# A change to a kernel

A Trainium2 kernel in raw Bass. Each change is traced through the code before it is run; then its result is given, and at the end why.

## The inputs

From the reference program:

~~~python
kernel_name = 'mk_flamingo_gated_d2_seqx_r8_09ebe9'
~~~

The reference program's inputs, by name, type and shape:

~~~text
x: float32 [2, 512, 128]
ctx_1024: float32 [2, 77, 128]
mask_Bx1xSxS2_ik1: int32 [2, 1, 512, 77]
g_xattn: float32 [2]
g_ffn: float32 [2]
L0_xattn_Wq: float32 [128, 128]
L0_xattn_bq: float32 [128]
L0_xattn_Wk: float32 [128, 128]
L0_xattn_bk: float32 [128]
L0_xattn_Wv: float32 [128, 128]
L0_xattn_bv: float32 [128]
L0_xattn_Wo: float32 [128, 128]
L0_xattn_bo: float32 [128]
L0_ffn_router_w: float32 [128, 8]
L0_ffn_w1: float32 [8, 128, 512]
L0_ffn_b1: float32 [8, 512]
L0_ffn_w2: float32 [8, 512, 128]
L0_ffn_b2: float32 [8, 128]
L0_ffn_sw1: float32 [128, 512]
L0_ffn_sb1: float32 [512]
L0_ffn_sw2: float32 [512, 128]
L0_ffn_sb2: float32 [128]
L1_xattn_Wv: float32 [128, 128]
L1_xattn_Wk: float32 [128, 128]
L1_xattn_Wq: float32 [128, 128]
L1_xattn_Wo: float32 [128, 128]
L1_xattn_bo: float32 [128]
L1_ffn_router_prob: float32 [4, 256, 4]
L1_ffn_norm_w: float32 [128]
L1_ffn_norm_b: float32 [128]
L1_ffn_q_w: float32 [128, 128]
L1_ffn_q_b: float32 [128]
L1_ffn_k_w: float32 [128, 128]
L1_ffn_k_b: float32 [128]
L1_ffn_v_w: float32 [128, 128]
L1_ffn_v_b: float32 [128]
L1_ffn_o_w: float32 [128, 128]
L1_ffn_o_b: float32 [128]
~~~

## The kernel

This version passes the check below. Parts that the changes do not touch are left out, as marked.

~~~python
from contextlib import ExitStack
import numpy as np
import concourse.bass as bass
from concourse import mybir
F32 = mybir.dt.float32
BF16 = mybir.dt.bfloat16
I32 = mybir.dt.int32
U16 = mybir.dt.uint16
ALU = mybir.AluOpType
ACT = mybir.ActivationFunctionType
AX = mybir.AxisListType
P = 128
B = 2
S = 512
D = 128
NT = B * S // P
TB = S // P
H = 16
DH = D // H
NK = 77
E = 8
F = 512
FC = F // P
CAP = 320
SLOTS = E * CAP
ST = SLOTS // P
NTOK = B * S
ROW = D + 1
H2 = 8
DH2 = D // H2
EPS = 1e-5
SHARED_SCALE = 0.1
BIG = 0x7180
ONE = 0x3F80
NONE = 4096.0
FEPS = float(np.finfo(np.float32).eps)
MASKED_ROWS = NK + 3 * H
HEADS_OF = [H2 >> e for e in range(TB)]
NQ = [P * sum(h < n for n in HEADS_OF) for h in range(H2)]
QM2 = [(e, h) for e in range(TB) for h in range(HEADS_OF[e])]
D_BANKS = [[(0, 0)], [(1, 0), (5, 384)], [(2, 0), (6, 256)], [(3, 0), (7, 256)]]
D_WIDTH = 1792
P2AT = {0: 0, 1: 512, 5: 896, 2: 1024, 6: 1280, 3: 1408, 7: 1664}
P2H4 = TB * D_WIDTH
O_AT = [[(0, 0)], [(1, 0), (4, 3 * P)], [(2, 0), (5, 2 * P), (6, 3 * P)], [(3, 0), (7, 2 * P)]]
COLS = ["bqA", "bkA", "bqD", "bkD", "nw", "nb", "zero"] + [f"hm{i}" for i in range(4)] + ["hd0", "hd1"] + \
    [f"sb1_{c}" for c in range(FC)] + [f"b1_{k}" for k in range(E * FC)]
COL = {name: i for i, name in enumerate(COLS)}
NCOL = len(COLS)
PACK = [("ident", P), ("cols", NCOL), ("wkA", P), ("ctxT", B * NK),
# ... lines 51 to 58 left out
NPACK = _at
PACK_CUT = [0, PACK_AT["wqA"][0], PACK_AT["woA"][0], NPACK]
BPACK = [("ones", P), ("identb", P), ("big4", 4 * NK), ("selA", H * NK), ("selC", 4 * NK), ("selD", 2 * P), ("tri", P)]
# ... lines 62 to 65 left out
NBPACK = _at
BPACK_CUT = [0, BPACK_AT["selA"][0], NBPACK]
UNITS = [("A", 0), ("A", 1), ("C", 0), ("C", 1), ("D", 0), ("D", 1)]
UNIT = {u: i for i, u in enumerate(UNITS)}
LN = {(L, b): 2 * i + b for i, L in enumerate("ABCD") for b in range(B)}
WKB = 4
WARM_X = {("A", 0): 8, ("A", 1): 0, ("B", 0): 0, ("B", 1): 18, ("C", 0): 60, ("C", 1): 6, ("D", 0): 0, ("D", 1): 0}
def bank_jobs():
    jobs = []
    def add(who, *names):
        jobs.extend((name, who) for name in names)
    def mx(L, b, lo, hi):
        add("dve", *[("mx", L, b, n) for n in range(lo, hi)])
    add("act", ("k", "A"))
    add("dve", ("some", 0))
    add("act", ("xT", "A", 0))
    add("dve", ("some", 1), ("q", "A", 0))
    add("act", ("v", "A"))
    mx("A", 0, 0, 4)
    add("act", ("xT", "A", 1))
    mx("A", 0, 4, 8)
    add("dve", ("q", "A", 1))
    mx("A", 0, 8, 16)
    add("dve", ("nT", "A", 0))
    add("act", ("k", "C"), ("v", "C"))
    mx("A", 1, 0, 8)
    add("act", ("pv", "A", 0, 0))
    mx("A", 1, 8, 12)
    add("dve", ("tm", "A", 0, 0))
    mx("A", 1, 12, 16)
    add("dve", ("nT", "A", 1))
    add("act", ("pv", "A", 0, 1))
    add("dve", ("tm", "A", 0, 1))
    add("act", ("onT", "A", 0), ("pv", "A", 1, 0))
    add("dve", ("y", "A", 0), ("tm", "A", 1, 0))
    add("act", ("pv", "A", 1, 1), ("xT", "B", 0))
    add("dve", ("tm", "A", 1, 1))
    add("act", ("onT", "A", 1))
    add("dve", ("logits", 0), ("y", "A", 1))
    add("act", ("xT", "B", 1))
    add("dve", ("logits", 1), ("pos", 0), ("pos", 1), ("sh", 0), ("sh", 1))
    add("act", *[("xg", n) for n in range(ST // 4)])
    add("dve", *[("eo", i) for i in range(ST)])
    add("act", ("xT", "C", 0), ("q", "C", 0))
    mx("C", 0, 0, 4)
    add("act", ("xT", "C", 1))
    mx("C", 0, 4, 8)
    add("act", ("q", "C", 1))
    mx("C", 0, 8, 16)
    add("dve", ("nT", "C", 0))
    mx("C", 1, 0, 8)
    add("act", ("pv", "C", 0, 0))
    mx("C", 1, 8, 12)
    add("dve", ("tm", "C", 0, 0))
    mx("C", 1, 12, 16)
    add("dve", ("nT", "C", 1))
    add("act", ("pv", "C", 0, 1))
    add("dve", ("tm", "C", 0, 1))
    add("act", ("onT", "C", 0), ("pv", "C", 1, 0))
    add("dve", ("y", "C", 0), ("tm", "C", 1, 0))
    add("act", ("pv", "C", 1, 1), ("xT", "D", 0), ("q", "D", 0), ("k", "D", 0))
    add("dve", ("tm", "C", 1, 1))
    mx("D", 0, 0, 2)
    add("act", ("onT", "C", 1))
    mx("D", 0, 2, 4)
    add("dve", ("v", "D", 0), ("y", "C", 1))
    mx("D", 0, 4, 10)
    add("act", ("xT", "D", 1))
    mx("D", 0, 10, 15)
    add("dve", ("nT", "D", 0))
    add("act", ("h4", 0), ("q", "D", 1), ("k", "D", 1))
    add("dve", ("v", "D", 1))
    mx("D", 1, 0, 15)
    add("dve", ("nT", "D", 1))
    add("act", ("pv", "D", 0), ("h4", 1))
    add("dve", ("tm", "D", 0))
    add("act", ("pv", "D", 1))
    add("dve", ("onT", "D", 0), ("y", "D", 0), ("tm", "D", 1))
    add("act", ("onT", "D", 1))
    add("dve", ("y", "D", 1))
    return jobs
JOBS = bank_jobs()
JOB = {name: n for n, (name, _) in enumerate(JOBS)}
def taken(n):
    who = JOBS[n][1]
    return who, sum(1 for _, w in JOBS[:n + 1] if w == who)
def build(nc, a, out):
    with ExitStack() as ctx:
        def sb(name, shape, dt=F32):
            return ctx.enter_context(nc.sbuf_tensor(name, shape, dt))
        def sem(name):
            return ctx.enter_context(nc.semaphore(name))
        def dram(name, shape, dt):
            return nc.dram_tensor(name, shape, dt, kind="Internal").ap()
        ts = ctx.enter_context(nc.psum_tensor("ts", [P, 4, 512], F32))
        wk = ctx.enter_context(nc.psum_tensor("wk", [P, WKB, 512], F32))
        x = sb("x", [P, NT, D])
        xn = sb("xn", [P, NT, ROW])
        xb = sb("xb", [P, NT, D])
        xT = sb("xT", [P, NTOK])
        xTD = sb("xTD", [P, B, S])
        pk = sb("pk", [P, NPACK])
        bpk = sb("bpk", [P, NBPACK], U16)
        vrow = sb("vrow", [1, 2 * P])
        y12 = sb("y12", [P, 2, NT, D])
        y_flat = y12[:, :, :, :].rearrange("p c t d -> p (c t d)")
        maskT = y_flat[0:NK, 0:NTOK].bitcast(I32)
        maskn = y_flat[:, NTOK:NTOK + NT * NK].bitcast(I32).rearrange("p (t k) -> p t k", k=NK)
        mnegT = sb("mnegT", [NK, NTOK], BF16)
        nspA = sb("nspA", [P, NT, P], BF16)
        nsp = sb("nsp", [P, TB, P], BF16)
        nsT = [sb(f"nsT{b}", [P, S], BF16) for b in range(B)]
        nmx = sb("nmx", [P, TB, H])
        nmr = sb("nmr", [P, TB, H])
        someB = [sb(f"someB{b}", [P, S]) for b in range(B)]
        qT = [sb(f"qT{b}", [P, S]) for b in range(B)]
        kblk = {L: sb(f"kblk{L}", [P, B, 4, NK]) for L in "AC"}
        vst = {L: sb(f"vst{L}", [NK, 2 * B, 2, 4, 32]) for L in "AC"}
        hb = sb("hb", [P, 4])
        hbd = sb("hbd", [P, 2])
# ... lines 186 to 203 left out
        onT = [sb(f"onT{b}", [P, S]) for b in range(B)]
# ... lines 205 to 214 left out
        prs = [pr[i][:, :].rearrange("p (r j n) -> p r j n", r=4, j=4) for i in range(2)]
        def pack(name):
            lo, hi = PACK_AT[name]
            return pk[:, lo:hi]
        def bpack(name):
            lo, hi = BPACK_AT[name]
            return bpk[:, lo:hi].bitcast(BF16)
        def col(name):
            at = PACK_AT["cols"][0] + COL[name]
            return pk[:, at:at + 1]
        ident, identb, onesb = pack("ident"), bpack("identb"), bpack("ones")
        ctxT = pack("ctxT")
        selA = bpack("selA").rearrange("p (h k) -> p h k", h=H)
        selC = bpack("selC").rearrange("p (r k) -> p r k", r=4)
# ... lines 229 to 236 left out
        first = sb("first", [P, NT])
# ... lines 238 to 252 left out
        bpk_in = [sem(f"bpk_in{i}") for i in range(2)]
        moe_in = [sem(f"moe_in{i}") for i in range(3)]
        half_ready, vst_zero, nsp_zero, xTD_zero = sem("half_ready"), sem("vst_zero"), sem("nsp_zero"), sem("xTD_zero")
        vst2_zero, tok_ready = sem("vst2_zero"), sem("tok_ready")
        dve = sem("dve_chain")
        pol = sem("pool_chain")
        hb_ready, tg_ready, tgs_ready, bias_ready = sem("hb_ready"), sem("tg_ready"), sem("tgs_ready"), sem("bias_ready")
        mneg_ready, mnegn_ready = sem("mneg_ready"), sem("mnegn_ready")
        var_ready, rstd_ready, xn_ready, xb_ready = sem("var_ready"), sem("rstd_ready"), sem("xn_ready"), sem("xb_ready")
        job_mm, job_dve, job_act = sem("job_mm"), sem("job_dve"), sem("job_act")
        nsp_ready = sem("nsp_ready")
        s_mm, s_exp = sem("s_mm"), sem("s_exp")
        pv1_mm = sem("pv1_mm")
        x_moe = sem("x_moe")
        ex_ready, hot_ready, slot_ready, dst_ready = (sem(n) for n in ("ex_ready", "hot_ready", "slot_ready", "dst_ready"))
        hid_mm, hid_act = sem("hid_mm"), sem("hid_act")
        fill_src, fill_xs, fill_y, scat = (sem(n) for n in ("fill_src", "fill_xs", "fill_y", "scat"))
        xg_in = [sem(f"xg_in{n}") for n in range(ST // 4)]
        y_in = [sem(f"y_in{b}") for b in range(B)]
        y_scats = [sem(f"y_scat{i}") for i in range(4)]
        out_sem = sem("out_sem")
        def done(*name):
            who, value = taken(JOB[name])
            return (job_dve if who == "dve" else job_act), value
        def s_index(L, b, r):
            return 4 * UNIT[L, b] + r
        block = ctx.enter_context(nc.Block())
        @block.sync
        def _(sp):
            def load_pack(i):
                sl = slice(PACK_CUT[i], PACK_CUT[i + 1])
                sp.dma_start(pk[:, sl], a["pk"][:, sl]).then_inc(pk_in[i], 16)
            def load_bpack(i):
                sl = slice(BPACK_CUT[i], BPACK_CUT[i + 1])
                sp.dma_start(bpk[:, sl], a["bpk"][:, sl]).then_inc(bpk_in[i], 16)
            load_pack(0)
            sp.dma_start(x[:, 0:TB, :], a["x"][:, 0:TB, :]).then_inc(x_in[0], 16)
            load_pack(1)
            sp.dma_start(x[:, TB:NT, :], a["x"][:, TB:NT, :]).then_inc(x_in[1], 16)
            load_bpack(1)
            load_pack(2)
            sp.dma_start(rw[:, :], a["rw"]).then_inc(moe_in[0], 16)
            sp.dma_start(sw1[:, :], a["sw1"]).then_inc(moe_in[0], 16)
            sp.dma_start(sw2[:, :, :], a["sw2"]).then_inc(moe_in[0], 16)
            for e in range(0, E, 2):
                sp.dma_start(w1[:, e:e + 2, :], a["w1"][:, e:e + 2, :]).then_inc(moe_in[1], 16)
                sp.dma_start(w2[:, e:e + 2, :, :], a["w2"][:, e:e + 2, :, :]).then_inc(moe_in[2], 16)
            sp.dma_start(b2[:, :, :], a["b2"]).then_inc(moe_in[2], 16)
            sp.wait_ge(fill_src, 1)
            sp.dma_start(xs_d.rearrange("(i p) r -> p i r", p=P), fill[:, :].unsqueeze(1).broadcast_to([P, ST, ROW])).then_inc(fill_xs, 16)
            sp.dma_start(y_d.rearrange("(c t p) d -> p (c t) d", p=P, t=NT), fill[:, 0:D].unsqueeze(1).broadcast_to([P, 2 * NT, D])).then_inc(fill_y, 16)
            sp.wait_ge(scat, 16 * 2 * NT)
            xs_v = xs_d.rearrange("(i p) r -> p i r", p=P)
            for n in range(ST // 4):
                sp.dma_start(xg[:, 4 * n:4 * n + 4, :], xs_v[:, 4 * n:4 * n + 4, :]).then_inc(xg_in[n], 16)
            for i in range(4):
                sp.wait_ge(y_scats[i], 16 * (ST // 4))
            y_v = y_d.rearrange("(c t p) d -> p c t d", p=P, t=NT)
            for b in range(B):
                for c in range(2):
                    t = slice(TB * b, TB * b + TB)
                    sp.dma_start(y12[:, c, t, :], y_v[:, c, t, :]).then_inc(y_in[b], 16)
            for b in range(B):
                sp.wait_ge(*done("y", "D", b))
                sp.dma_start(out[:, TB * b:TB * b + TB, :], xb[:, TB * b:TB * b + TB, :]).then_inc(out_sem, 16)
            sp.wait_ge(out_sem, 32)
        @block.gpsimd
        def _(pool):
            n_own = [0]
            def own(ins):
                n_own[0] += 1
                ins.then_inc(pol, 1)
                pool.wait_ge(pol, n_own[0])
            def zero_values(L):
                own(pool.memset(vst[L][:, :, :, :, :], 0.0))
                for m in range(2):
                    pool.memset(vst[L][:, :, m, :, 16 * m + DH:16 * m + DH + 1], 1.0).then_inc(vst_zero, 1)
            def pow_rstd(L, b):
                n = 2 if L == "D" else 1
                pool.wait_ge(var_ready, LN[L, b] + 1)
                pool.tensor_tensor(rstd[:, b, 0:n, :], ve[:, b, 0:n, :],
                                   half[:, 0:n * TB].rearrange("p (n t) -> p n t", n=n), ALU.pow).then_inc(rstd_ready, 1)
# ... lines 335 to 350 left out
            BIAS = {"boA": (0, tg[:, 0:1]), "sb2": (1, tgs[:, 0:1]), "boC": (2, tg[:, 1:2]), "obD": (3, tg[:, 3:4])}
# ... lines 352 to 354 left out
            def x_bias(L, b, i, x_ready, value):
                pool.wait_ge(x_ready, value)
                t = slice(TB * b, TB * b + TB)
                pool.tensor_tensor(xb[:, t, :], x[:, t, :], bias[:, i, :].unsqueeze(1).broadcast_to([P, TB, D]),
                                   ALU.add).then_inc(xb_ready, 1)
# ... lines 360 to 365 left out
            for c in range(2):
                pool.wait_ge(slot_ready, c + 1)
                for t in range(NT):
                    pool.indirect_dma_start(xs_d, bass.IndirectOffsetOnAxis(ap=slot_i[:, c, t:t + 1], axis=0),
                                            xn[:, t, :], None, bounds_check=SLOTS - 1, oob_is_err=False).then_inc(scat, 16)
            pool.wait_ge(dst_ready, 1)
            pool.wait_ge(fill_y, 16)
            for i in range(ST):
                pool.wait_ge(*done("eo", i))
                pool.indirect_dma_start(y_d, bass.IndirectOffsetOnAxis(ap=dst_i[:, i:i + 1], axis=0),
                                        ostage[:, i % 4, :], None, bounds_check=2 * NTOK - 1, oob_is_err=False).then_inc(y_scats[i % 4], 16)
            for b in range(B):
                pow_rstd("C", b)
            for b in range(B):
                x_bias("C", b, 2, x_moe, b + 1)
            pool.wait_ge(job_mm, JOB["eo", ST - 1] + 1)
            own(pool.memset(vst2, 0.0))
            pool.memset(vst2[:, :, :, :, DH2:DH2 + 1], 1.0).then_inc(vst2_zero, 1)
# ... lines 384 to 397 left out
        def _(pe):
            seen = [0]
            def bank(*name):
                n = JOB[name]
                assert n == seen[0], (name, JOBS[seen[0]])
                seen[0] += 1
                if n >= WKB:
                    who, value = taken(n - WKB)
                    pe.wait_ge(job_dve if who == "dve" else job_act, value)
                return wk[:, n % WKB, :]
            def keep_warm(w, n):
                for _ in range(n):
                    pe.matmul(w, onesb, bpk[:, 0:S].bitcast(BF16), start=True, stop=True)
            def after(*name):
                pe.wait_ge(*done(*name))
            def columns(L, b):
                return xTD[:, b, :] if L == "D" else xT[:, S * b:S * b + S]
            def transposes_x(L, b):
                w = bank("xT", L, b)
                keep_warm(w, WARM_X[L, b])
                for t in range(TB):
                    pe.wait_ge(xn_ready, TB * LN[L, b] + t + 1)
                    m = pe.transpose(w[:, P * t:P * t + P], xn[:, TB * b + t, 0:D], ident)
                m.then_inc(job_mm, 1)
            def project(name, L, b):
                w = bank(name, L, b)
                after("xT", L, b)
                if name == "v":
                    for t in range(TB):
                        m = pe.matmul(w[:, P * t:P * t + P], columns(L, b)[:, P * t:P * t + P], pack("wvD"), start=True, stop=True)
                else:
                    m = pe.matmul(w, pack(f"w{name}{L}"), columns(L, b), start=True, stop=True)
                m.then_inc(job_mm, 1)
            def context_keys(L):
                w = bank("k", L)
                pe.matmul(w[:, 0:B * NK], pack(f"wk{L}"), ctxT, start=True, stop=True).then_inc(job_mm, 1)
            def context_values(L):
                w = bank("v", L)
                for b in range(B):
                    m = pe.matmul(w[0:NK, P * b:P * b + P], ctxT[:, NK * b:NK * b + NK], pack(f"wv{L}"),
                                  start=True, stop=(L == "C"))
                    if L == "A":
                        m = pe.matmul(w[0:NK, P * b:P * b + P], vrow[0:1, P:P + NK], vrow[0:1, 0:P], start=False, stop=True)
                m.then_inc(job_mm, 1)
            def any_kept(b):
                w = bank("some", b)
                pe.wait_ge(mneg_ready, b + 1)
                pe.matmul(w, onesb[0:NK, :], mnegT[:, S * b:S * b + S], start=True, stop=True).then_inc(job_mm, 1)
            def maxima(L, b, lo, hi):
                if lo == 0:
# ... lines 448 to 450 left out
                for pair in pairs:
# ... lines 452 to 458 left out
                    for n in pair:
# ... lines 460 to 464 left out
                        else:
                            t, j = n // 4, n % 4
                            m = pe.matmul(banks[n][:, 0:4 * NK], qT[b][32 * j:32 * j + 32, P * t:P * t + P],
                                          kblk[L][32 * j:32 * j + 32, b, :, :].rearrange("p i k -> p (i k)"),
                                          start=(L == "C"), stop=True, skip_group_check=True)
                        m.then_inc(job_mm, 1)
            def transposes_max(L, b):
                w = bank("nT", L, b)
                keep_warm(w, 8)
                w = w.bitcast(BF16)
                pe.wait_ge(nsp_ready, UNIT[L, b] + 1)
                rows = MASKED_ROWS if L == "A" else P
                if L == "A":
                    pe.wait_ge(mnegn_ready, 1)
                for t in range(TB):
                    src = nspA[:, TB * b + t, 0:rows] if L == "A" else nsp[:, t, :]
                    m = pe.transpose(w[0:rows, P * t:P * t + P], src, identb)
                m.then_inc(job_mm, 1)
            def scores(L, b, r):
                n = s_index(L, b, r)
                if r == 0:
                    after("nT", L, b)
                    if (L, b) == ("C", 0):
                        pe.wait_ge(hid_act, 2 * FC + FC * E)
                if n > 0:
                    pe.wait_ge(s_exp, 2 * n)
                if L == "D":
                    for j in range(4):
                        for i, (h, at) in enumerate(D_BANKS[j]):
                            pe.matmul(ts[:, j, at:at + NQ[h]], kd[32 * j:32 * j + 32, b, h // 4, P * r:P * r + P],
                                      qT[b][32 * j:32 * j + 32, 0:NQ[h]], start=(i == 0), stop=False, skip_group_check=True)
                    for j in range(4):
                        for h, at in D_BANKS[j]:
                            m = pe.matmul(ts[:, j, at:at + NQ[h]], selD[32 * j:32 * j + 32, h // 4, :],
                                          nsT[b][32 * j:32 * j + 32, 0:NQ[h]], start=False, stop=True, skip_group_check=True)
                        if j % 2 == 1:
                            m.then_inc(s_mm, 1)
                    return
                for j in range(4):
                    pe.matmul(ts[0:NK, j, :], kblk[L][32 * j:32 * j + 32, b, r, :], qT[b][32 * j:32 * j + 32, :], start=True, stop=False)
                for j in range(4):
                    if L == "A":
                        m = pe.matmul(ts[0:NK, j, :], selA[0:MASKED_ROWS, 4 * j + r, :], nsT[b][0:MASKED_ROWS, :], start=False, stop=True)
                    else:
                        m = pe.matmul(ts[0:NK, j, :], selC[32 * j:32 * j + 32, r, :], nsT[b][32 * j:32 * j + 32, :], start=False, stop=True)
                    if j % 2 == 1:
                        m.then_inc(s_mm, 1)
            def scores_h4(b):
                w = bank("h4", b)
                after("nT", "D", b)
                for kt in range(TB):
                    pe.matmul(w[:, P * kt:P * kt + P], kd[0:32, b, 1, P * kt:P * kt + P], qT[b][0:32, 0:P],
                              start=(kt == 0), stop=False, skip_group_check=True)
                pe.matmul(w.rearrange("p (k q) -> p k q", k=TB), selD[0:32, 1, :], nsT[b][0:32, 0:P].unsqueeze(1).broadcast_to([32, TB, P]),
                          start=False, stop=True, skip_group_check=True).then_inc(job_mm, 1)
            def values(L, b, k):
                w = bank("pv", L, b, k)
                if (b, k) == (0, 0):
                    after("v", L)
                pe.wait_ge(s_exp, 2 * (s_index(L, b, 2 * k + 1) + 1))
                for r in (2 * k, 2 * k + 1):
                    for j in range(4):
                        m = pe.matmul(w[32 * j:32 * j + 32, :], vst[L][:, 2 * b + k, r % 2, j, :], prs[UNIT[L, b] % 2][0:NK, r, j, :],
                                      start=(r % 2 == 0), stop=(r % 2 == 1), skip_group_check=True)
                m.then_inc(job_mm, 1)
            def values_d(w, b, kt):
                pe.wait_ge(s_exp, 2 * (s_index("D", b, kt) + 1))
                if kt == 0:
                    after("v", "D", b)
                    after("h4", b)
                p2 = pr[UNIT["D", b] % 2]
                for i in range(3):
                    for j in range(4):
                        if i < len(O_AT[j]):
                            h, at = O_AT[j][i]
                            src = P2H4 + P * kt if h == 4 else D_WIDTH * kt + P2AT[h]
                            m = pe.matmul(w[32 * j:32 * j + 32, at:at + NQ[h]], vst2[:, b, kt, h, :], p2[:, src:src + NQ[h]],
                                          start=(kt == 0 and i == 0), stop=(kt == TB - 1), skip_group_check=True)
                return m
            def token_major(L, b, k):
                w = bank("tm", L, b, k)
                after("pv", L, b, k)
                for t in range(TB):
                    m = pe.transpose(w[:, P * t:P * t + P], oT[b][:, k, P * t:P * t + P], ident)
                m.then_inc(job_mm, 1)
            def channel_major(L, b):
                w = bank("onT", L, b)
                after("tm", L, b, 1)
                for t in range(TB):
                    m = pe.transpose(w[:, P * t:P * t + P], on[b][:, t, :], ident)
                m.then_inc(job_mm, 1)
            def project_out(L, b):
                w = bank("y", L, b)
                after("onT", L, b)
                for t in range(TB):
                    m = pe.matmul(w[:, P * t:P * t + P], onT[b][:, P * t:P * t + P], pack(f"wo{L}"), start=True, stop=True)
                m.then_inc(job_mm, 1)
            def token_major_d(b):
                w = bank("tm", "D", b)
                after("pv", "D", b)
                for t in range(TB):
                    n = P if t < TB - 1 else 96
                    m = pe.transpose(w[:, P * t:P * t + n], oT[b][0:n, 0, P * t:P * t + P], ident[0:n, 0:n])
                m.then_inc(job_mm, 1)
            def channel_major_d(b):
                w = bank("onT", "D", b)
                after("tm", "D", b)
                for e in range(TB):
                    n = D >> e
                    m = pe.transpose(w[0:n, P * e:P * e + P], on[b][:, e, 0:n], ident)
                m.then_inc(job_mm, 1)
            def project_out_d(b):
                w = bank("y", "D", b)
                after("onT", "D", b)
                for e in range(TB):
                    n = D >> e
                    m = pe.matmul(w[:, P * e:P * e + n], onT[b][0:n, P * e:P * e + P], pack("woD")[0:n, 0:n], start=True, stop=True)
                m.then_inc(job_mm, 1)
            def logits(b):
                w = bank("logits", b)
                after("xT", "B", b)
                if b == 0:
                    pe.wait_ge(moe_in[0], 48)
                for t in range(TB):
                    m = pe.matmul(w[:, E * t:E * t + E], xT[:, S * b + P * t:S * b + P * t + P], rw[:, :], start=True, stop=True)
                m.then_inc(job_mm, 1)
            def positions(c):
                w = bank("pos", c)
                pe.wait_ge(hot_ready, c + 1)
                chosen = hotb[:, c, :, :].rearrange("p t e -> p (t e)")
                wv = w[:, 0:NT * E].rearrange("p (t e) -> p t e", t=NT)
                pe.matmul(w[:, 0:NT * E], bpack("tri"), chosen, start=True, stop=False, skip_group_check=True)
                for t in range(NT - 1):
                    m = pe.matmul(wv[:, t + 1:, :], onesb, hotb[:, c, t, :].unsqueeze(1).broadcast_to([P, NT - 1 - t, E]),
                                  start=False, stop=(c == 1 and t == NT - 2), skip_group_check=True)
                if c == 0:
                    m = pe.matmul(w[:, NT * E:2 * NT * E], onesb, chosen, start=False, stop=True, skip_group_check=True)
                m.then_inc(job_mm, 1)
            def hidden(n, lhs, rhs, width):
                if n >= 4:
                    pe.wait_ge(hid_act, n - 3)
                elif n == 0:
                    pe.wait_ge(s_exp, 2 * (s_index("A", 1, 3) + 1))
                pe.matmul(ts[:, n % 4, 0:width], lhs, rhs, start=True, stop=True).then_inc(hid_mm, 1)
            def shared_out(b):
                w = bank("sh", b)
                pe.wait_ge(hid_act, 2 * FC)
                for t in range(TB):
                    for c in range(FC):
                        m = pe.matmul(w[:, P * t:P * t + P], hs[:, c, S * b + P * t:S * b + P * t + P], sw2[:, c, :],
                                      start=(c == 0), stop=(c == FC - 1))
                m.then_inc(job_mm, 1)
            def gathered(n):
                w = bank("xg", n)
                if n == 0:
                    keep_warm(w, 40)
                pe.wait_ge(xg_in[n], 16)
                for j in range(4):
                    m = pe.transpose(w[:, P * j:P * j + P], xg[:, 4 * n + j, 0:D], ident)
                m.then_inc(job_mm, 1)
            def expert_hidden(e):
                if e == 0:
                    pe.wait_ge(moe_in[1], 16 * (E // 2))
                after("xg", (CAP * (e + 1) - 1) // 512)
                for c in range(FC):
                    hidden(2 * FC + FC * e + c, w1[:, e, P * c:P * c + P], xgT[:, CAP * e:CAP * e + CAP], CAP)
            def expert_out(i):
                w = bank("eo", i)
                k, r = 2 * (i // 5), i % 5
                pieces = {0: [(k, 0, P, 0)], 1: [(k, P, P, 0)], 2: [(k, 2 * P, 64, 0), (k + 1, 0, 64, 64)],
                          3: [(k + 1, 64, P, 0)], 4: [(k + 1, 64 + P, P, 0)]}[r]
                for e, s0, m_, p0 in pieces:
                    pe.wait_ge(hid_act, 2 * FC + FC * e + FC)
                    for c in range(FC):
                        m = pe.matmul(w[p0:p0 + m_, 0:D], he[:, e % 3, c, s0:s0 + m_], w2[:, e, c, :],
                                      start=(c == 0), stop=(c == FC - 1))
                m.then_inc(job_mm, 1)
            pe.wait_ge(pk_in[0], 16)
            context_keys("A")
            pe.wait_ge(bpk_in[0], 16)
            any_kept(0)
            transposes_x("A", 0)
            any_kept(1)
            pe.wait_ge(pk_in[1], 16)
            project("q", "A", 0)
            pe.wait_ge(vrow_in, 16)
            context_values("A")
            maxima("A", 0, 0, 4)
            transposes_x("A", 1)
            maxima("A", 0, 4, 8)
            project("q", "A", 1)
            maxima("A", 0, 8, 16)
            transposes_max("A", 0)
            pe.wait_ge(pk_in[2], 16)
            context_keys("C")
            context_values("C")
            pe.wait_ge(bpk_in[1], 16)
            def first_unit(L):
                scores(L, 0, 0)
                maxima(L, 1, 0, 4)
                scores(L, 0, 1)
                maxima(L, 1, 4, 8)
                scores(L, 0, 2)
                values(L, 0, 0)
                maxima(L, 1, 8, 12)
                scores(L, 0, 3)
                token_major(L, 0, 0)
                maxima(L, 1, 12, 16)
                transposes_max(L, 1)
                values(L, 0, 1)
            def second_unit(L):
                scores(L, 1, 0)
                token_major(L, 0, 1)
                scores(L, 1, 1)
                channel_major(L, 0)
                scores(L, 1, 2)
                values(L, 1, 0)
                project_out(L, 0)
                scores(L, 1, 3)
                token_major(L, 1, 0)
                values(L, 1, 1)
            first_unit("A")
            second_unit("A")
            transposes_x("B", 0)
            token_major("A", 1, 1)
            channel_major("A", 1)
            logits(0)
            project_out("A", 1)
            transposes_x("B", 1)
            logits(1)
            for c in range(FC):
                for b in range(B):
                    hidden(2 * c + b, sw1[:, P * c:P * c + P], xT[:, S * b:S * b + S], S)
                if c < 2:
                    positions(c)
            shared_out(0)
            shared_out(1)
            for n in range(ST // 4):
                gathered(n)
            expert_hidden(0)
            pe.wait_ge(moe_in[2], 16 * (E // 2 + 1))
            for e in range(E):
                if e + 1 < E:
                    expert_hidden(e + 1)
                for i in ((5 * (e // 2), 5 * (e // 2) + 1) if e % 2 == 0 else (5 * (e // 2) + 2, 5 * (e // 2) + 3, 5 * (e // 2) + 4)):
                    expert_out(i)
            transposes_x("C", 0)
# ... lines 712 to 746 left out
            for kt in range(TB):
                m = values_d(w, 0, kt)
            m.then_inc(job_mm, 1)
            scores_h4(1)
            scores("D", 1, 0)
            token_major_d(0)
            scores("D", 1, 1)
            w = bank("pv", "D", 1)
            values_d(w, 1, 0).then_inc(job_mm, 1)
            channel_major_d(0)
            scores("D", 1, 2)
# ... lines 758 to 766 left out
        def _(act):
            def job(*name):
                n = JOB[name]
                act.wait_ge(job_mm, n + 1)
                return wk[:, n % WKB, :]
            def copy_out(dst, *name):
                act.activation(dst, job(*name), ACT.Copy).then_inc(job_act, 1)
            def take_xT(L, b):
                if L != "D":
                    copy_out(xT[:, S * b:S * b + S], "xT", L, b)
                    return
                w = job("xT", L, b)
                act.wait_ge(xTD_zero, b + 1)
                for t in range(TB):
                    n = D >> t
                    m = act.activation(xTD[0:n, b, P * t:P * t + P], w[0:n, P * t:P * t + P], ACT.Identity,
                                       scale=col("nw")[0:n], bias=col("nb")[0:n])
                m.then_inc(job_act, 1)
            def take_context_keys(L):
                w = job("k", L)[:, 0:B * NK].rearrange("p (b k) -> p b k", b=B)
                if L == "A":
                    act.wait_ge(hb_ready, 1)
                for i in range(4):
                    m = act.activation(kblk[L][:, :, i, :], w, ACT.Identity, scale=col(f"hm{i}"),
                                       bias=hb[:, i:i + 1] if L == "A" else col("zero"))
                m.then_inc(job_act, 1)
            def take_context_values(L):
                act.wait_ge(vst_zero, 2 if L == "A" else 4)
                w = job("v", L)[0:NK, 0:2 * D].rearrange("p (c m j d) -> p c m j d", c=2 * B, m=2, j=4)
                for m_ in range(2):
                    m = act.activation(vst[L][:, :, m_, :, 16 * m_:16 * m_ + DH], w[:, :, m_, :, :], ACT.Copy)
                m.then_inc(job_act, 1)
            def take_k2(b):
                w = job("k", "D", b)
                if b == 0:
                    act.wait_ge(hb_ready, 2)
                for v in range(2):
                    m = act.activation(kd[:, b, v, :], w, ACT.Identity, scale=col(f"hd{v}"), bias=hbd[:, v:v + 1])
                m.then_inc(job_act, 1)
            def exps(L, b, r):
                n = s_index(L, b, r)
                u = UNIT[L, b] % 2
                for i in range(2):
                    act.wait_ge(s_mm, 2 * n + i + 1)
                    if L != "D":
                        m = act.activation(prs[u][0:NK, r, 2 * i:2 * i + 2, :], ts[0:NK, 2 * i:2 * i + 2, :], ACT.Exp)
                    elif i == 0:
                        m = act.activation(pr[u][:, D_WIDTH * r:D_WIDTH * r + 1024].rearrange("p (c n) -> p c n", c=2), ts[:, 0:2, :], ACT.Exp)
                    else:
                        m = act.activation(pr[u][:, D_WIDTH * r + 1024:D_WIDTH * r + D_WIDTH].rearrange("p (c n) -> p c n", c=2),
                                           ts[:, 2:4, 0:384], ACT.Exp)
                    m.then_inc(s_exp, 1)
            def exp_h4(b):
                act.activation(pr[UNIT["D", b] % 2][:, P2H4:P2H4 + S], job("h4", b), ACT.Exp).then_inc(job_act, 1)
            act.dma_start(maskT, a["maskT"]).then_inc(mask_in, 16)
            sl = slice(BPACK_CUT[0], BPACK_CUT[1])
            act.dma_start(bpk[:, sl], a["bpk"][:, sl]).then_inc(bpk_in[0], 16)
            act.dma_start(vrow[:, :], a["vrow"]).then_inc(vrow_in, 16)
            act.dma_start(maskn, a["maskn"]).then_inc(maskn_in, 16)
            take_context_keys("A")
            take_xT("A", 0)
            act.wait_ge(pk_in[1], 16)
            act.activation(tg[:, :], pack("gates"), ACT.Tanh).then_inc(tg_ready, 1)
            take_context_values("A")
            take_xT("A", 1)
            take_context_keys("C")
            take_context_values("C")
            def attention(L):
                exps(L, 0, 0)
                exps(L, 0, 1)
                exps(L, 0, 2)
                copy_out(oT[0][:, 0, :], "pv", L, 0, 0)
                exps(L, 0, 3)
                copy_out(oT[0][:, 1, :], "pv", L, 0, 1)
                exps(L, 1, 0)
                exps(L, 1, 1)
                copy_out(onT[0][:, :], "onT", L, 0)
                exps(L, 1, 2)
                copy_out(oT[1][:, 0, :], "pv", L, 1, 0)
                exps(L, 1, 3)
                copy_out(oT[1][:, 1, :], "pv", L, 1, 1)
            attention("A")
            take_xT("B", 0)
            copy_out(onT[1][:, :], "onT", "A", 1)
            take_xT("B", 1)
            act.wait_ge(*done("logits", 1))
            act.activation(gates[:, :, :], lg[:, :, :], ACT.Exp).then_inc(ex_ready, 1)
            for n in range(2 * FC):
                c, b = n // 2, n % 2
                act.wait_ge(hid_mm, n + 1)
                act.activation(hs[:, c, S * b:S * b + S], ts[:, n % 4, :], ACT.Silu, bias=col(f"sb1_{c}")).then_inc(hid_act, 1)
            for n in range(ST // 4):
                copy_out(xgT[:, 512 * n:512 * n + 512], "xg", n)
            for e in range(E):
                if e >= 3:
                    last = 5 * ((e - 3) // 2) + (2 if (e - 3) % 2 == 0 else 4)
                    act.wait_ge(job_mm, JOB["eo", last] + 1)
                for c in range(FC):
                    n = 2 * FC + FC * e + c
                    act.wait_ge(hid_mm, n + 1)
                    act.activation(he[:, e % 3, c, :], ts[:, n % 4, 0:CAP], ACT.Silu, bias=col(f"b1_{FC * e + c}")).then_inc(hid_act, 1)
            for b in range(B):
                take_xT("C", b)
                copy_out(qT[b][:, :], "q", "C", b)
            attention("C")
            def take_q2(b):
                act.activation(qT[b][:, :], job("q", "D", b), ACT.Identity, bias=col("bqD")).then_inc(job_act, 1)
            take_xT("D", 0)
            take_q2(0)
            take_k2(0)
            copy_out(onT[1][:, :], "onT", "C", 1)
            take_xT("D", 1)
            exp_h4(0)
            exps("D", 0, 0)
            take_q2(1)
            take_k2(1)
# ... lines 883 to 891 left out
            act.activation(oT[1][:, 0, 0:3 * P], w[:, 0:3 * P], ACT.Copy)
            act.activation(oT[1][0:96, 0, 3 * P:4 * P], w[0:96, 3 * P:4 * P], ACT.Copy).then_inc(job_act, 1)
            w = job("onT", "D", 1)
            for e in range(TB):
                n = D >> e
                m = act.activation(onT[1][0:n, P * e:P * e + P], w[0:n, P * e:P * e + P], ACT.Copy)
            m.then_inc(job_act, 1)
        @block.vector
        def _(v):
            n_own = [0]
            def own(ins):
                n_own[0] += 1
                ins.then_inc(dve, 1)
                v.wait_ge(dve, n_own[0])
            def job(*name):
                n = JOB[name]
                v.wait_ge(job_mm, n + 1)
                return wk[:, n % WKB, :]
            def norm_stats(L, b):
                for t in range(TB):
                    m = v.bn_stats(stats[:, t, :], x[:, TB * b + t, :])
                own(m)
                for t in range(TB):
                    m = v.bn_aggr(mv[:, b, t, :], stats[:, t, :])
                own(m)
                if L == "D":
                    v.tensor_scalar(ve[:, b, 1, :], mv[:, b, :, 1], 1.0 + EPS, EPS * EPS, ALU.mult, ALU.add)
                v.tensor_scalar(ve[:, b, 0, :], mv[:, b, :, 1], EPS, None, ALU.add).then_inc(var_ready, 1)
            def norm(L, b):
                v.wait_ge(rstd_ready, LN[L, b] + 1)
                for t in range(TB):
                    v.tensor_scalar(xn[:, TB * b + t, 0:D], x[:, TB * b + t, :], mv[:, b, t, 0:1],
                                    rstd[:, b, 1 if L == "D" else 0, t:t + 1], ALU.subtract, ALU.mult).then_inc(xn_ready, 1)
            def take_maxima(L, b, lo, hi):
                for n in range(lo, hi):
                    w = job("mx", L, b, n)
                    if L == "D":
                        e, h = QM2[n]
                        at = H2 * e + 2 * (h % 4) + h // 4
                        dst, src = nmx[:, :, :].rearrange("p t h -> p (t h)")[:, at:at + 1], w
                    else:
                        t, j = n // 4, n % 4
                        dst, src = nmx[:, t, 4 * j:4 * j + 4], w[:, 0:4 * NK].rearrange("p (i k) -> p i k", k=NK)
                    v.tensor_reduce(dst, src, AX.X, ALU.max, negate=True).then_inc(job_dve, 1)
            def split_maxima(L, b):
                v.wait_ge(*done("mx", L, b, (len(QM2) if L == "D" else H) - 1))
                if L == "A":
                    src, rest = nmx[:, :, :], nmr[:, :, :]
# ... lines 940 to 950 left out
            def take_nT(L, b):
                rows = MASKED_ROWS if L == "A" else P
                w = job("nT", L, b).bitcast(BF16)
                v.tensor_copy(nsT[b][0:rows, :], w[0:rows, 0:S]).then_inc(job_dve, 1)
            def mask_terms(b):
                if b == 0:
                    v.wait_ge(mask_in, 16)
                v.tensor_scalar(mnegT[:, S * b:S * b + S], maskT[:, S * b:S * b + S], 0.0, -1.0, ALU.is_equal, ALU.mult).then_inc(mneg_ready, 1)
            def take_any_kept(b):
                w = job("some", b)
                v.tensor_scalar(someB[b][:, :], w, 0.5 - NK, None, ALU.is_gt).then_inc(job_dve, 1)
            def take_q(b):
                w = job("q", "A", b)
                v.wait_ge(*done("some", b))
                v.scalar_tensor_tensor(qT[b][:, :], w, col("bqA"), someB[b][:, :], ALU.add, ALU.mult).then_inc(job_dve, 1)
            def divide(L, b, k):
                w = job("tm", L, b, k)
                wv = w.rearrange("p (t g r) -> p t g r", t=TB, r=16)
                own(v.reciprocal(rden[:, :].rearrange("p (t g) -> p t g", t=TB), wv[:, :, :, DH]))
                v.tensor_tensor(on[b][:, :, 64 * k:64 * k + 64].rearrange("p t (g d) -> p t g d", d=DH), wv[:, :, :, 0:DH],
                                rden[:, :].rearrange("p (t g) -> p t g", t=TB).unsqueeze(3).broadcast_to([P, TB, 8, DH]),
                                ALU.mult).then_inc(job_dve, 1)
# ... lines 973 to 990 left out
            def residual(L, b):
# ... lines 992 to 1003 left out
                m.then_inc(job_dve, 1)
                v.wait_ge(*done("y", L, b))
            def take_v2(b):
                w = job("v", "D", b)
                v.wait_ge(vst2_zero, 1)
                v.tensor_tensor(vst2[:, b, :, :, 0:DH2], w.rearrange("p (t h d) -> p t h d", t=TB, d=DH2),
                                pack("vbD").rearrange("p (h d) -> p h d", d=DH2).unsqueeze(1).broadcast_to([P, TB, H2, DH2]),
                                ALU.add).then_inc(job_dve, 1)
            def take_logits(b):
                w = job("logits", b)
                lv = w[:, 0:TB * E].rearrange("p (t e) -> p t e", e=E)
                t = slice(TB * b, TB * b + TB)
                own(v.tensor_reduce(best[:, t], lv, AX.X, ALU.max))
                v.tensor_tensor(lg[:, t, :], lv, best[:, t].unsqueeze(2).broadcast_to([P, TB, E]), ALU.subtract).then_inc(job_dve, 1)
            def take_onT(b):
                w = job("onT", "D", b)
                for e in range(TB):
                    n = D >> e
                    m = v.tensor_copy(onT[b][0:n, P * e:P * e + P], w[0:n, P * e:P * e + P])
                m.then_inc(job_dve, 1)
# ... lines 1024 to 1047 left out
            def cross_attention(L, following):
                take_maxima(L, 1, 0, 12)
                divide(L, 0, 0)
                take_maxima(L, 1, 12, 16)
                split_maxima(L, 1)
                take_nT(L, 1)
                divide(L, 0, 1)
                residual(L, 0)
                norm_stats(following, 0)
                divide(L, 1, 0)
                norm(following, 0)
                divide(L, 1, 1)
# ... lines 1060 to 1070 left out
            def choose(src, c):
                own(v.tensor_reduce(g12[:, c, :], src, AX.X, ALU.max))
                own(v.tensor_tensor(cand[:, :, :], src, wide(g12[:, c, :]), ALU.is_equal))
                own(v.tensor_tensor(cand[:, :, :], cand[:, :, :], iota8, ALU.mult))
                own(v.tensor_reduce(first[:, :], cand[:, :, :], AX.X, ALU.min))
                v.tensor_tensor(hotb[:, c, :, :], iota8, wide(first[:, :]), ALU.is_equal).then_inc(hot_ready, 1)
                v.tensor_tensor(hot[:, c, :, :], iota8, wide(first[:, :]), ALU.is_equal)
                own(v.tensor_scalar(s12[:, c, :], first[:, :], float(CAP), float(CAP * E), ALU.mult, ALU.add))
            def slots(c):
                w = job("pos", c)
                wv = w[:, 0:NT * E].rearrange("p (t e) -> p t e", t=NT)
                if c == 0:
                    v.tensor_tensor(rt[:, c, :, :], wv, hot[:, c, :, :], ALU.mult)
                    v.tensor_reduce(n1[:, :], w[:, NT * E:2 * NT * E].rearrange("p (t e) -> p e t", e=E), AX.X, ALU.add).then_inc(job_dve, 1)
                    v.wait_ge(*done("pos", 0))
                    v.tensor_scalar(n1[:, :], n1[:, :], float(CAP), None, ALU.min)
                else:
                    v.tensor_tensor(rt[:, c, :, :], wv, n1[:, :].unsqueeze(1).broadcast_to([P, NT, E]), ALU.add).then_inc(job_dve, 1)
                    v.wait_ge(*done("pos", 1))
                    own(v.tensor_tensor(rt[:, c, :, :], rt[:, c, :, :], hot[:, c, :, :], ALU.mult))
                own(v.tensor_reduce(p12[:, c, :], rt[:, c, :, :], AX.X, ALU.add))
# ... lines 1092 to 1123 left out
            for i in range(ST):
# ... lines 1125 to 1133 left out
                m.then_inc(job_dve, 1)
            v.wait_ge(*done("sh", 1))
            def combine(b):
                v.wait_ge(y_in[b], 32)
                for t in range(TB * b, TB * b + TB):
                    m = v.scalar_tensor_tensor(xb[:, t, :], y12[:, 0, t, :], g12[:, 0, t:t + 1], xb[:, t, :], ALU.mult, ALU.add)
                own(m)
                for t in range(TB * b, TB * b + TB):
                    m = v.scalar_tensor_tensor(x[:, t, :], y12[:, 1, t, :], g12[:, 1, t:t + 1], xb[:, t, :], ALU.mult, ALU.add)
                m.then_inc(x_moe, 1)
                v.wait_ge(x_moe, b + 1)
# ... lines 1145 to 1172 left out
def head_columns():
    val = [(4 * j + r) * DH + d for r in range(4) for j in range(4) for d in range(DH)]
    att = [(4 * j + 2 * k + m) * DH + d for k in range(2) for j in range(4) for m in range(2) for d in range(DH)]
    mat = [(4 * v + j) * DH2 + d for j in range(4) for v in range(2) for d in range(DH2)]
    return val, att, mat
def layout(inp):
    val, att, mat = head_columns()
    f = np.float32
    def wide(row):
        return np.broadcast_to(np.asarray(row, f), (P, len(row)))
# ... lines 1183 to 1194 left out
    parts = {
# ... lines 1196 to 1203 left out
        "iota8": wide(np.tile(np.arange(E) - E, NT)), "tok": np.arange(NT)[None, :] * P + part[:, None],
# ... lines 1205 to 1239 left out
def kernel(**inputs):
# ... lines 1241 to 1244 left out
    for name, arr in layout({name: np.asarray(value) for name, value in inputs.items()}).items():
        arr = np.ascontiguousarray(arr)
        arrays[f"in_{name}"] = arr
        args[name] = nc.dram_tensor(f"in_{name}", arr.shape, mybir.dt.from_np(arr.dtype), kind="ExternalInput").ap()
    out = nc.dram_tensor("out_x", (P, NT, D), F32, kind="ExternalOutput").ap()
# ... lines 1250 to 1253 left out
~~~

## The check

Each version is built for the chip and then run in the instruction-level simulator with its race detector on. The run must end, and the outputs must be finite and agree with the reference within bounds. A version can fail by a data race, a semaphore race, a deadlock, NaN or inf, wrong values, a read of memory that it has not written, or a refusal by the build. The simulator fills memory that was never written with NaN and refuses most reads of bytes that still belong to an earlier tile. The race detector takes semaphore waits and drains, with what follows from them, as order. Queue order serves between TensorE's matmuls and transposes, except in the row-tile case below; on another engine it does not order a compute instruction's write after an earlier compute instruction's read, whatever the distance. It also counts as data races, when nothing orders them, two engines on one PSUM bank and 32-partition quadrant, reads included; two matmuls from different row tiles of one tiling mode into one bank and quadrant; and two Pool instructions in which different Q7 cores both read or both write the same 16 partitions, the cores being counted from each operand's start partition. A wait on an engine's compute instruction covers its earlier compute instructions. Most reads of SBUF or PSUM bytes last written under another tensor's name are refused, padding included.

## Change 1, to the kernel above

~~~diff
--- before.py
+++ after.py
@@ -87,17 +87,19 @@
     add("dve", ("q", "A", 1))
     mx("A", 0, 8, 16)
     add("dve", ("nT", "A", 0))
-    add("act", ("k", "C"), ("v", "C"))
+    add("act", ("k", "C"))
     mx("A", 1, 0, 8)
     add("act", ("pv", "A", 0, 0))
     mx("A", 1, 8, 12)
     add("dve", ("tm", "A", 0, 0))
     mx("A", 1, 12, 16)
     add("dve", ("nT", "A", 1))
-    add("act", ("pv", "A", 0, 1))
+    add("act", ("pv", "A", 0, 1), *[("s", "A", 1, 1, j) for j in range(4)])
     add("dve", ("tm", "A", 0, 1))
-    add("act", ("onT", "A", 0), ("pv", "A", 1, 0))
-    add("dve", ("y", "A", 0), ("tm", "A", 1, 0))
+    add("act", ("pv", "A", 1, 0), ("onT", "A", 0))
+    add("dve", ("y", "A", 0))
+    add("act", ("v", "C"))
+    add("dve", ("tm", "A", 1, 0))
     add("act", ("pv", "A", 1, 1), ("xT", "B", 0))
     add("dve", ("tm", "A", 1, 1))
     add("act", ("onT", "A", 1))
@@ -119,9 +121,9 @@
     add("dve", ("tm", "C", 0, 0))
     mx("C", 1, 12, 16)
     add("dve", ("nT", "C", 1))
-    add("act", ("pv", "C", 0, 1))
+    add("act", ("pv", "C", 0, 1), *[("s", "C", 1, 1, j) for j in range(4)])
     add("dve", ("tm", "C", 0, 1))
-    add("act", ("onT", "C", 0), ("pv", "C", 1, 0))
+    add("act", ("pv", "C", 1, 0), ("onT", "C", 0))
     add("dve", ("y", "C", 0), ("tm", "C", 1, 0))
     add("act", ("pv", "C", 1, 1), ("xT", "D", 0), ("q", "D", 0), ("k", "D", 0))
     add("dve", ("tm", "C", 1, 1))
@@ -146,6 +148,8 @@
     return jobs
 JOBS = bank_jobs()
 JOB = {name: n for n, (name, _) in enumerate(JOBS)}
+WK_ROUNDS = {(L, 1): 1 for L in "AC"}
+assert all(JOB["s", L, b, r, 0] % 2 == 0 for (L, b), r in WK_ROUNDS.items())
 def taken(n):
     who = JOBS[n][1]
     return who, sum(1 for _, w in JOBS[:n + 1] if w == who)
@@ -274,8 +278,13 @@
         def done(*name):
             who, value = taken(JOB[name])
             return (job_dve if who == "dve" else job_act), value
+        TS_ROUNDS = [(L, b, r) for L, b in UNITS for r in range(4) if WK_ROUNDS.get((L, b)) != r]
         def s_index(L, b, r):
-            return 4 * UNIT[L, b] + r
+            return TS_ROUNDS.index((L, b, r))
+        def exps_done(L, b, r):
+            if WK_ROUNDS.get((L, b)) == r:
+                return done("s", L, b, r, 3)
+            return s_exp, 2 * (s_index(L, b, r) + 1)
         block = ctx.enter_context(nc.Block())
         @block.sync
         def _(sp):
@@ -509,6 +518,18 @@
                         m = pe.matmul(ts[0:NK, j, :], selC[32 * j:32 * j + 32, r, :], nsT[b][32 * j:32 * j + 32, :], start=False, stop=True)
                     if j % 2 == 1:
                         m.then_inc(s_mm, 1)
+            def scores_wk(L, b):
+                r = WK_ROUNDS[L, b]
+                banks = {}
+                for j in range(4):
+                    banks[j] = bank("s", L, b, r, j)
+                    pe.matmul(banks[j][0:NK, :], kblk[L][32 * j:32 * j + 32, b, r, :], qT[b][32 * j:32 * j + 32, :], start=True, stop=False)
+                for j in range(4):
+                    if L == "A":
+                        m = pe.matmul(banks[j][0:NK, :], selA[0:MASKED_ROWS, 4 * j + r, :], nsT[b][0:MASKED_ROWS, :], start=False, stop=True)
+                    else:
+                        m = pe.matmul(banks[j][0:NK, :], selC[32 * j:32 * j + 32, r, :], nsT[b][32 * j:32 * j + 32, :], start=False, stop=True)
+                    m.then_inc(job_mm, 1)
             def scores_h4(b):
                 w = bank("h4", b)
                 after("nT", "D", b)
@@ -521,8 +542,8 @@
                 w = bank("pv", L, b, k)
                 if (b, k) == (0, 0):
                     after("v", L)
-                pe.wait_ge(s_exp, 2 * (s_index(L, b, 2 * k + 1) + 1))
                 for r in (2 * k, 2 * k + 1):
+                    pe.wait_ge(*exps_done(L, b, r))
                     for j in range(4):
                         m = pe.matmul(w[32 * j:32 * j + 32, :], vst[L][:, 2 * b + k, r % 2, j, :], prs[UNIT[L, b] % 2][0:NK, r, j, :],
                                       start=(r % 2 == 0), stop=(r % 2 == 1), skip_group_check=True)
@@ -657,7 +678,6 @@
             transposes_max("A", 0)
             pe.wait_ge(pk_in[2], 16)
             context_keys("C")
-            context_values("C")
             pe.wait_ge(bpk_in[1], 16)
             def first_unit(L):
                 scores(L, 0, 0)
@@ -674,13 +694,15 @@
                 values(L, 0, 1)
             def second_unit(L):
                 scores(L, 1, 0)
+                scores_wk(L, 1)
+                scores(L, 1, 2)
                 token_major(L, 0, 1)
-                scores(L, 1, 1)
+                values(L, 1, 0)
                 channel_major(L, 0)
-                scores(L, 1, 2)
-                values(L, 1, 0)
+                scores(L, 1, 3)
                 project_out(L, 0)
-                scores(L, 1, 3)
+                if L == "A":
+                    context_values("C")
                 token_major(L, 1, 0)
                 values(L, 1, 1)
             first_unit("A")
@@ -816,6 +838,13 @@
                         m = act.activation(pr[u][:, D_WIDTH * r + 1024:D_WIDTH * r + D_WIDTH].rearrange("p (c n) -> p c n", c=2),
                                            ts[:, 2:4, 0:384], ACT.Exp)
                     m.then_inc(s_exp, 1)
+            def exps_wk(L, b):
+                r = WK_ROUNDS[L, b]
+                first = JOB["s", L, b, r, 0]
+                for i in range(2):
+                    n = first + 2 * i
+                    act.wait_ge(job_mm, n + 2)
+                    act.activation(prs[UNIT[L, b] % 2][0:NK, r, 2 * i:2 * i + 2, :], wk[0:NK, n % WKB:n % WKB + 2, :], ACT.Exp).then_inc(job_act, 2)
             def exp_h4(b):
                 act.activation(pr[UNIT["D", b] % 2][:, P2H4:P2H4 + S], job("h4", b), ACT.Exp).then_inc(job_act, 1)
             act.dma_start(maskT, a["maskT"]).then_inc(mask_in, 16)
@@ -830,7 +859,6 @@
             take_context_values("A")
             take_xT("A", 1)
             take_context_keys("C")
-            take_context_values("C")
             def attention(L):
                 exps(L, 0, 0)
                 exps(L, 0, 1)
@@ -839,11 +867,13 @@
                 exps(L, 0, 3)
                 copy_out(oT[0][:, 1, :], "pv", L, 0, 1)
                 exps(L, 1, 0)
-                exps(L, 1, 1)
-                copy_out(onT[0][:, :], "onT", L, 0)
+                exps_wk(L, 1)
                 exps(L, 1, 2)
                 copy_out(oT[1][:, 0, :], "pv", L, 1, 0)
+                copy_out(onT[0][:, :], "onT", L, 0)
                 exps(L, 1, 3)
+                if L == "A":
+                    take_context_values("C")
                 copy_out(oT[1][:, 1, :], "pv", L, 1, 1)
             attention("A")
             take_xT("B", 0)
~~~

### Trace

1. Hunks in order.
- `bank_jobs`, A: `("v","C")` leaves its place after `("k","C")`. Four `("s","A",1,1,j)` jobs join after pv A 0 1, pv A 1 0 now precedes onT A 0, and v C sits between y A 0 and tm A 1 0.
- `bank_jobs`, C: the same four jobs join and the same swap is made.
- `WK_ROUNDS` and a parity assert are new.
- `TS_ROUNDS`, `s_index` and `exps_done` renumber `s_mm`/`s_exp`.
- `scores_wk` is new on TensorE, writing four `wk` banks.
- `values` waits per round.
- `context_values("C")` moves into `second_unit("A")`, which is reordered.
- `exps_wk` is new on ScalarE, with `then_inc(job_act, 2)`. `take_context_values("C")` moves and `attention` is reordered.

2. Job numbers by hand: k A 0, some0 1, xT A0 2, some1 3, q A0 4, v A 5, mx A0 6-9, xT A1 10, mx 11-14, q A1 15, mx 16-23, nT A0 24, k C 25, mx A1 26-33, pv A00 34, mx 35-38, tm A00 39, mx 40-43, nT A1 44, pv A01 45, s 46-49, tm A01 50, pv A10 51, onT A0 52, y A0 53, v C 54, tm A10 55, pv A11 56, xT B0 57, tm A11 58, onT A1 59, logits0 60, y A1 61, xT B1 62. The TensorE order is `values(A,0,1)`, `scores_wk`, `token_major(0,1)`, `values(1,0)`, `channel_major(0)`, `project_out(0)`, `context_values("C")`, `token_major(1,0)`, `values(1,1)`, then xT B 0. That is 45, 46-49, 50, 51, 52, 53, 54, 55, 56, 57, so the assert in `bank` holds.

3. ScalarE must consume its jobs in list order, since `taken` counts them. `attention("A")` takes 34, 45, 46-49, 51, 52, 54, 56, followed by 57, 59, 62. That is increasing. VectorE takes 50, 53, 55, 58 through `divide(0,1)`, `residual`, `divide(1,0)`, `divide(1,1)`. Its order is untouched and matches.

4. Do the two-bank reads stay in range? For A, 46 % 4 = 2, so the exps read `wk[...,2:4,:]` and then 48 % 4 = 0, `0:2`. For C: logits1 63, pos 64-65, sh 66-67, xg 68-72, eo 73-92, xT C0 93, q 94, mx 95-98, xT C1 99, mx 100-103, q C1 104, mx 105-112, nT 113, mx 114-121, pv 122, mx 123-126, tm 127, mx 128-131, nT C1 132, pv C01 133, s 134-137. 134 is even and 134 % 4 = 2. The assert passes and the slices are the same.

5. Does each exp start only after both banks are final? It waits `job_mm >= n + 2`: 48 for the first, 50 for the second. Increments sit only on the second-pass matmuls, one per j in job order. 48 therefore means that jobs 46 and 47 are complete, as the Trainium skill states that matmuls complete in program order. While ScalarE reads banks 2 and 3, TensorE finishes banks 0 and 1, so no bank is shared.

6. Who held the four banks before? Job 46 waits for 42 and 47 for 43 (VectorE maxima), 48 for 44 (nT A1, VectorE), and 49 for 45 (ScalarE copy of pv A01). Each reader is finished before the `start=True` write. Row tile j writes its own bank. The `selC` matmul of row tile j returns to that same bank, so within layer C's round two row tiles never meet in one bank.

7. The increment of 2: let a be `job_act` after job 45. The first exp moves it to a+2, the second to a+4. Job 50 needs a+1, 51 needs a+2, 52 needs a+3, 53 needs a+4. The banks of 46 and 47 are released together after one instruction that reads both, and 48 and 49 likewise. No wait is met too early. One in-order engine raises the semaphore, so no second increment competes. Is 2 a legal amount? The skill's overview lists compute semaphores as incrementing by 1. It shows no build check on it, and the printed lines settle nothing further; some risk remains.

8. Renumbering: A is indices 0-3 for b=0, then A10 4, A12 5, A13 6, with C00 at 7 and D00 at 14. `scores(A,1,2)` waits `s_exp >= 10`, which is `exps(A,1,0)` done, the last reader of `ts`. `scores(A,1,3)` waits 12. `exps(A,1,2)` waits `s_mm` 11 and 12. TensorE gives two increments per `ts` round, so this agrees. Printed calls never ask `s_index` for round (1,1); `values` goes through `exps_done`. `hidden(0)` waits 2*(6+1) = 14, the last A exponential.

9. `values(A,1,0)`: r=0 waits `s_exp >= 10`, r=1 waits `done("s","A",1,1,3)` = a+4. Both halves of `prs[1]` row 1 are then written. `values(A,1,1)` waits 12 and 14. No needed wait was lost.

10. Could the engines lock? TensorE at job 49 needs the pv A01 copy. ScalarE makes that right after `exps(0,3)`, and `values(0,1)` is already issued. `scores(1,2)` needs only `exps(1,0)`. Job 50 needs the first wk exp, whose matmuls precede it. `channel_major(0)` needs `divide(0,1)`, fed by 50. ScalarE's onT copy needs 52, issued before `scores(1,3)`. `project_out(0)` needs that copy. v C (54) needs `divide(0,1)` for its bank. ScalarE meets v C after `exps(1,3)`, and TensorE reaches it without waiting on anything later in the ScalarE list. 55 needs the pv A10 copy, 56 needs the onT copy, 57 needs y A0 from VectorE, 58 needs v C taken. Every edge points back.

11. The moved v C: `pe.wait_ge(pk_in[2], 16)` stays earlier on TensorE, so `wvC` is loaded. ScalarE still waits `vst_zero >= 4`, a value it used to require even earlier. The first reader of `vst["C"]`, `values("C",0,0)`, still does `after("v", L)`, now with the value of job 54.

12. Overwrites: `prs[1]` row 1 in C is written after `job_mm >= 136`, far past `values(A,1,0)`. `nsT[1]` and `qT[1]` are next written after waits on later `job_mm` counts than `scores_wk`'s matmuls. `onT[0]` in C is written after `job_mm` covers `project_out(A,0)`. `oT[1]` in C likewise follows `token_major(A,1,*)`.

13. `maxima` is partly left out. Its A1 jobs now start at 26 instead of 27, and the pairing lines are unseen. Its banks come from `bank`, whose waits follow the new numbers. A0 already has starts of both parities (6, 11, 16), so parity is no assumption there. From xT B0 (53 before, 57 now) to pv C01 the shift is 4, and from xT D0 it is 8, so bank numbers in those two parts are unchanged.

14. Values: the accumulation is the same pair, `start=True` and then `start=False`, on 77 partitions of a private bank. `selA` index `4 * j + r` and `prs[..., r, 2i:2i+2]` match `scores` and `exps`. Nothing numeric differs.

15. Weighing: no fault was found. The riskiest access is the two-bank ScalarE read of `wk`, closed by `act.wait_ge(job_mm, n + 2)` and, for reuse, by the in-order `then_inc(job_act, 2)`. The residue is the legality of an increment of 2 and the unseen `maxima` and D-unit lines. The version is expected to pass.

Verdict before the run: it passes the check (chance of passing: 85 in 100).

### Result

The version passed the check. It also gave the right result on a Trainium2 chip.

## Why change 1 passed

A near version was refused by the build:

~~~text
AssertionError: (('tm', 'A', 0, 1), (('s', 'A', 1, 1, 0), 'act'))
  line 687, in _: second_unit("A")
  line 677, in second_unit: token_major(L, 0, 1)
  line 545, in token_major: w = bank("tm", L, b, k)
  line 402, in bank: assert n == seen[0], (name, JOBS[seen[0]])
~~~

From that version to this one (the hunks that bear on the fault; 5 others are left out):

~~~diff
--- before.py
+++ after.py
@@ -147,4 +149,6 @@
 JOBS = bank_jobs()
 JOB = {name: n for n, (name, _) in enumerate(JOBS)}
+WK_ROUNDS = {(L, 1): 1 for L in "AC"}
+assert all(JOB["s", L, b, r, 0] % 2 == 0 for (L, b), r in WK_ROUNDS.items())
 def taken(n):
     who = JOBS[n][1]
@@ -275,6 +279,11 @@
             who, value = taken(JOB[name])
             return (job_dve if who == "dve" else job_act), value
+        TS_ROUNDS = [(L, b, r) for L, b in UNITS for r in range(4) if WK_ROUNDS.get((L, b)) != r]
         def s_index(L, b, r):
-            return 4 * UNIT[L, b] + r
+            return TS_ROUNDS.index((L, b, r))
+        def exps_done(L, b, r):
+            if WK_ROUNDS.get((L, b)) == r:
+                return done("s", L, b, r, 3)
+            return s_exp, 2 * (s_index(L, b, r) + 1)
         block = ctx.enter_context(nc.Block())
         @block.sync
@@ -510,4 +519,16 @@
                     if j % 2 == 1:
                         m.then_inc(s_mm, 1)
+            def scores_wk(L, b):
+                r = WK_ROUNDS[L, b]
+                banks = {}
+                for j in range(4):
+                    banks[j] = bank("s", L, b, r, j)
+                    pe.matmul(banks[j][0:NK, :], kblk[L][32 * j:32 * j + 32, b, r, :], qT[b][32 * j:32 * j + 32, :], start=True, stop=False)
+                for j in range(4):
+                    if L == "A":
+                        m = pe.matmul(banks[j][0:NK, :], selA[0:MASKED_ROWS, 4 * j + r, :], nsT[b][0:MASKED_ROWS, :], start=False, stop=True)
+                    else:
+                        m = pe.matmul(banks[j][0:NK, :], selC[32 * j:32 * j + 32, r, :], nsT[b][32 * j:32 * j + 32, :], start=False, stop=True)
+                    m.then_inc(job_mm, 1)
             def scores_h4(b):
                 w = bank("h4", b)
@@ -522,6 +543,6 @@
                 if (b, k) == (0, 0):
                     after("v", L)
-                pe.wait_ge(s_exp, 2 * (s_index(L, b, 2 * k + 1) + 1))
                 for r in (2 * k, 2 * k + 1):
+                    pe.wait_ge(*exps_done(L, b, r))
                     for j in range(4):
                         m = pe.matmul(w[32 * j:32 * j + 32, :], vst[L][:, 2 * b + k, r % 2, j, :], prs[UNIT[L, b] % 2][0:NK, r, j, :],
@@ -675,11 +695,13 @@
             def second_unit(L):
                 scores(L, 1, 0)
+                scores_wk(L, 1)
+                scores(L, 1, 2)
                 token_major(L, 0, 1)
-                scores(L, 1, 1)
+                values(L, 1, 0)
                 channel_major(L, 0)
-                scores(L, 1, 2)
-                values(L, 1, 0)
+                scores(L, 1, 3)
                 project_out(L, 0)
-                scores(L, 1, 3)
+                if L == "A":
+                    context_values("C")
                 token_major(L, 1, 0)
                 values(L, 1, 1)
@@ -817,4 +839,11 @@
                                            ts[:, 2:4, 0:384], ACT.Exp)
                     m.then_inc(s_exp, 1)
+            def exps_wk(L, b):
+                r = WK_ROUNDS[L, b]
+                first = JOB["s", L, b, r, 0]
+                for i in range(2):
+                    n = first + 2 * i
+                    act.wait_ge(job_mm, n + 2)
+                    act.activation(prs[UNIT[L, b] % 2][0:NK, r, 2 * i:2 * i + 2, :], wk[0:NK, n % WKB:n % WKB + 2, :], ACT.Exp).then_inc(job_act, 2)
             def exp_h4(b):
                 act.activation(pr[UNIT["D", b] % 2][:, P2H4:P2H4 + S], job("h4", b), ACT.Exp).then_inc(job_act, 1)
~~~

The easiest thing to break is the match between `JOBS` and the order in which TensorE takes banks. The code's own rule decides it: `bank` runs `assert n == seen[0], (name, JOBS[seen[0]])`.

In the near version the list already held `("s", "A", 1, 1, 0)`, the one such job that the message names, but `second_unit` went from `scores(L, 1, 0)` straight to `token_major(L, 0, 1)`. The message shows this: `tm A 0 1` asked for a bank while `s A 1 1 0` was next. This version puts `scores_wk(L, 1)` between them, and its `bank("s", L, b, r, j)` takes jobs 46 to 49 before `tm` takes 50.

The same round must then be consumed. `act.wait_ge(job_mm, n + 2)` holds each exponential until both of its banks are final (48, then 50). 46 % 4 is 2, so `n % WKB:n % WKB + 2` reads banks 2 and 3, then 0 and 1. `then_inc(job_act, 2)` keeps the count equal to what `taken` computes and frees both banks only after the one instruction that reads them.

`TS_ROUNDS` drops that round from `s_mm` and `s_exp`, and `exps_done` sends `values` to the right semaphore. No run shows these later lines missing; the build stopped at the assert.

The trace in hindsight. The forecast was right. Step 2 decided it: the recount gives 45, 46-49, 50, 51, 52, 53, 54, 55, 56, 57 for TensorE, as `JOBS` has it. Steps 4, 5, 7 and 8 close the two-bank read, its wait, the increment of 2 and the `s_exp` values 10, 12 and 14; all recount correctly. The result settles step 7's doubt: an increment of 2 on `job_act` is accepted by build and simulator, and the chip run gave the right result. Step 13 rested on the left-out lines of `maxima`, and step 3 partly on those of `residual`; the pass shows neither broke.

To carry over. When work moves into a rotating bank list, check that every listed job has a TensorE call at that exact place, and that an instruction consuming two jobs waits for both and raises the consumer count by two.
